# Filler matmuls on the tensor engine around gating, ranking and the first expert gather

A Trainium2 kernel in raw Bass, reviewed for correctness before it was run.

## The reference

~~~python
import numpy as np
import jax
import jax.numpy as jnp
def _softmax(x, axis=-1):
    return jax.nn.softmax(x, axis=axis)
def _gelu(x):
    return jax.nn.gelu(x, approximate=True)
def _silu(x):
    return jax.nn.silu(x)
def _sigmoid(x):
    return jax.nn.sigmoid(x)
def _layernorm(x, axis=-1, eps=1e-05):
    m = jnp.mean(x, axis=axis, keepdims=True)
    v = jnp.var(x, axis=axis, keepdims=True)
    return (x - m) / jnp.sqrt(v + eps)
def _scatter_add(tgt, idx, src, axis=0):
    return tgt.at[idx].add(src)
def _segment_sum(src, seg, n):
    return jax.ops.segment_sum(src, seg, n)
kernel_name = 'mk_perceiver_d1_seqx_r2_d69334'
def setup_inputs(seed: int=0):
    np.random.seed(seed)
    _w = jnp.asarray
    def _rec_inputs():
        import jax
        import jax.numpy as jnp
        _rk = jax.random.key(seed)
        x = -0.0002928 + 1 * jax.random.normal(jax.random.fold_in(_rk, 1), (32, 32, 512), jnp.float32)
        _lenS = 32 - jax.random.randint(jax.random.fold_in(_rk, 7), (32,), 0, max(1, 32 // 4) + 1, jnp.int32)
        _lenS2 = 257 - jax.random.randint(jax.random.fold_in(_rk, 8), (32,), 0, max(1, 257 // 4) + 1, jnp.int32)
        _ctx_1024P = jax.random.normal(jax.random.fold_in(_rk, 11), (32, 16, 512), jnp.float32)
        _ctx_1024c = jax.random.dirichlet(jax.random.fold_in(_rk, 511), 0.3 * jnp.ones((16,), jnp.float32), (32, 257))
        _ctx_1024t = jnp.einsum('bsk,bkd->bsd', _ctx_1024c, _ctx_1024P)
        _ctx_1024t = _ctx_1024t * jax.lax.rsqrt(jnp.mean(jnp.square(_ctx_1024t)) + 1e-12) * 0.953939
        ctx_1024 = -1.39393e-06 + 0.999914 * (_ctx_1024t + 0.3 * jax.random.normal(jax.random.fold_in(_rk, 611), (32, 257, 512), jnp.float32))
        _validS = jnp.arange(32)[None, :] < _lenS[:, None]
        _validS2 = jnp.arange(257)[None, :] < _lenS2[:, None]
        _causal = jnp.tril(jnp.ones((32, 32), dtype=bool))
        mask_1x1xSxS2_ik0 = jnp.where(jnp.broadcast_to(_validS2[0:1, None, None, :], (1, 1, 32, 257)), 0, 1).astype(jnp.int32)
        return (x, ctx_1024, mask_1x1xSxS2_ik0)
    x, ctx_1024, mask_1x1xSxS2_ik0 = _rec_inputs()
    def _L0_xattn_setup():
        import jax, jax.numpy as jnp
        import numpy as np
        B, S, D, H = (2, 1024, 512, 16)
        DK = D // H
        key = jax.random.key(seed)
        ks = jax.random.split(key, 12)
        std = 1.0 / np.sqrt(D)
        inp = {'query': jax.random.normal(ks[0], (B, S, D), jnp.float32), 'key': jax.random.normal(ks[1], (B, S, D), jnp.float32), 'value': jax.random.normal(ks[2], (B, S, D), jnp.float32), 'mask': jnp.tril(jnp.ones((S, S), jnp.int32))[None, None, :, :], 'Wq': jax.random.normal(ks[3], (D, D), jnp.float32) * std, 'bq': jax.random.normal(ks[4], (D,), jnp.float32) * std, 'Wk': jax.random.normal(ks[5], (D, D), jnp.float32) * std, 'bk': jax.random.normal(ks[6], (D,), jnp.float32) * std, 'Wv': jax.random.normal(ks[7], (D, D), jnp.float32) * std, 'bv': jax.random.normal(ks[8], (D,), jnp.float32) * std, 'Wo': jax.random.normal(ks[9], (D, D), jnp.float32) * std, 'bo': jax.random.normal(ks[10], (D,), jnp.float32) * std}
        return inp
    _L0_xattn_all = _L0_xattn_setup()
    _L0_xattn_in = {k: v for k, v in _L0_xattn_all.items() if k in ('Wq', 'bq', 'Wk', 'bk', 'Wv', 'bv', 'Wo', 'bo')}
    del _L0_xattn_all
    def _L0_attn_setup():
        import jax, jax.numpy as jnp
        import numpy as np
        D = 512
        def _bind(a, b):
            return jnp.fft.irfft(jnp.fft.rfft(a, axis=-1) * jnp.fft.rfft(b, axis=-1), n=a.shape[-1], axis=-1)
        def _unbind(s, q):
            return jnp.fft.irfft(jnp.fft.rfft(s, axis=-1) * jnp.conj(jnp.fft.rfft(q, axis=-1)), n=q.shape[-1], axis=-1)
        key = jax.random.key(seed)
        ks = jax.random.split(key, 7)
        scale = 1.0 / np.sqrt(D)
        x = jax.random.normal(ks[0], (4, 2048, D), dtype=jnp.float32)
        Wq = jax.random.normal(ks[1], (D, D), dtype=jnp.float32) * scale
        Wk = jax.random.normal(ks[2], (D, D), dtype=jnp.float32) * scale
        Wv = jax.random.normal(ks[3], (D, D), dtype=jnp.float32) * scale
        bq = jnp.zeros((D,), jnp.float32)
        bk = jnp.zeros((D,), jnp.float32)
        bv = jnp.zeros((D,), jnp.float32)
        return {'x': x, 'Wq': Wq, 'bq': bq, 'Wk': Wk, 'bk': bk, 'Wv': Wv, 'bv': bv}
    _L0_attn_all = _L0_attn_setup()
    _L0_attn_in = {k: v for k, v in _L0_attn_all.items() if k in ('Wq', 'bq', 'Wk', 'bk', 'Wv', 'bv')}
    del _L0_attn_all
    def _L0_ffn_setup():
        import jax, jax.numpy as jnp
        import numpy as np
        D = 512
        H = 2048
        E = 8
        B, N = (2, 1024)
        key = jax.random.key(seed)
        ks = jax.random.split(key, 5)
        x = jax.random.normal(ks[0], (B, N, D), dtype=jnp.float32)
        W1 = jax.random.normal(ks[1], (E, D, H), dtype=jnp.float32) / np.sqrt(D)
        W2 = jax.random.normal(ks[2], (E, H, D), dtype=jnp.float32) / np.sqrt(H)
        Wg = jax.random.normal(ks[3], (D, E), dtype=jnp.float32) / np.sqrt(D)
        bg = jax.random.normal(ks[4], (E,), dtype=jnp.float32) * 0.01
        return {'x': x, 'W1': W1, 'W2': W2, 'Wg': Wg, 'bg': bg}
    _L0_ffn_all = _L0_ffn_setup()
    _L0_ffn_in = {k: v for k, v in _L0_ffn_all.items() if k in ('W1', 'W2', 'Wg', 'bg')}
    del _L0_ffn_all
    return {'x': x, 'ctx_1024': ctx_1024, 'mask_1x1xSxS2_ik0': mask_1x1xSxS2_ik0, 'L0_xattn_Wq': _L0_xattn_in['Wq'], 'L0_xattn_bq': _L0_xattn_in['bq'], 'L0_xattn_Wk': _L0_xattn_in['Wk'], 'L0_xattn_bk': _L0_xattn_in['bk'], 'L0_xattn_Wv': _L0_xattn_in['Wv'], 'L0_xattn_bv': _L0_xattn_in['bv'], 'L0_xattn_Wo': _L0_xattn_in['Wo'], 'L0_xattn_bo': _L0_xattn_in['bo'], 'L0_attn_Wq': _L0_attn_in['Wq'], 'L0_attn_bq': _L0_attn_in['bq'], 'L0_attn_Wk': _L0_attn_in['Wk'], 'L0_attn_bk': _L0_attn_in['bk'], 'L0_attn_Wv': _L0_attn_in['Wv'], 'L0_attn_bv': _L0_attn_in['bv'], 'L0_ffn_W1': _L0_ffn_in['W1'], 'L0_ffn_W2': _L0_ffn_in['W2'], 'L0_ffn_Wg': _L0_ffn_in['Wg'], 'L0_ffn_bg': _L0_ffn_in['bg']}
def reference(x, ctx_1024, mask_1x1xSxS2_ik0, L0_xattn_Wq, L0_xattn_bq, L0_xattn_Wk, L0_xattn_bk, L0_xattn_Wv, L0_xattn_bv, L0_xattn_Wo, L0_xattn_bo, L0_attn_Wq, L0_attn_bq, L0_attn_Wk, L0_attn_bk, L0_attn_Wv, L0_attn_bv, L0_ffn_W1, L0_ffn_W2, L0_ffn_Wg, L0_ffn_bg):
    import jax
    import jax.numpy as jnp
    def _L0_xattn_ref(query, key, value, mask, Wq, bq, Wk, bk, Wv, bv, Wo, bo):
        import jax, jax.numpy as jnp
        import numpy as np
        B, S, D, H = (2, 1024, 512, 16)
        DK = D // H
        b = query.shape[0]
        Q = query @ Wq.T + bq
        K = key @ Wk.T + bk
        V = value @ Wv.T + bv
        Q = Q.reshape(b, -1, H, DK).transpose(0, 2, 1, 3)
        K = K.reshape(b, -1, H, DK).transpose(0, 2, 1, 3)
        V = V.reshape(b, -1, H, DK).transpose(0, 2, 1, 3)
        scores = jnp.einsum('bhqd,bhkd->bhqk', Q, K) / jnp.sqrt(jnp.float32(DK))
        scores = jnp.where(mask == 0, -jnp.inf, scores)
        weights = jax.nn.softmax(scores, axis=-1)
        attn = jnp.einsum('bhqk,bhkd->bhqd', weights, V)
        attn = attn.transpose(0, 2, 1, 3).reshape(b, -1, D)
        return attn @ Wo.T + bo
    def _L0_attn_ref(x, Wq, bq, Wk, bk, Wv, bv):
        import jax, jax.numpy as jnp
        import numpy as np
        D = 512
        def _bind(a, b):
            return jnp.fft.irfft(jnp.fft.rfft(a, axis=-1) * jnp.fft.rfft(b, axis=-1), n=a.shape[-1], axis=-1)
        def _unbind(s, q):
            return jnp.fft.irfft(jnp.fft.rfft(s, axis=-1) * jnp.conj(jnp.fft.rfft(q, axis=-1)), n=q.shape[-1], axis=-1)
        q = jnp.einsum('bsd,de->bse', x, Wq) + bq
        k = jnp.einsum('bsd,de->bse', x, Wk) + bk
        v = jnp.einsum('bsd,de->bse', x, Wv) + bv
        x_k = _bind(k, v)
        s = jnp.sum(x_k, axis=1, keepdims=True)
        out = _unbind(s, q)
        return out
    def _L0_ffn_ref(x, W1, W2, Wg, bg):
        import jax, jax.numpy as jnp
        import numpy as np
        D = 512
        H = 2048
        E = 8
        B, N = (2, 1024)
        b, n, d = x.shape
        e = Wg.shape[1]
        xf = x.reshape(b * n, d)
        logits = xf @ Wg + bg
        one_hot = jax.nn.one_hot(jnp.argmax(logits, axis=-1), e, dtype=x.dtype)
        h = jax.nn.gelu(jnp.einsum('td,edh->eth', xf, W1), approximate=True)
        y = jnp.einsum('eth,ehd->etd', h, W2)
        out = jnp.einsum('etd,te->td', y, one_hot)
        return out.reshape(b, n, d)
    x = x + _L0_xattn_ref(_layernorm(x, axis=-1), ctx_1024, ctx_1024, mask_1x1xSxS2_ik0, L0_xattn_Wq, L0_xattn_bq, L0_xattn_Wk, L0_xattn_bk, L0_xattn_Wv, L0_xattn_bv, L0_xattn_Wo, L0_xattn_bo)
    x = x + _L0_attn_ref(_layernorm(x, axis=-1), L0_attn_Wq, L0_attn_bq, L0_attn_Wk, L0_attn_bk, L0_attn_Wv, L0_attn_bv)
    x = x + _L0_ffn_ref(_layernorm(x, axis=-1), L0_ffn_W1, L0_ffn_W2, L0_ffn_Wg, L0_ffn_bg)
    return x
_drawn_inputs = setup_inputs
def setup_inputs(seed=0):
    import zlib
    import numpy as np
    out = dict(_drawn_inputs(seed))
    spreads = {'L0_attn_bq': (0.0, 0.1), 'L0_attn_bk': (0.0, 0.1), 'L0_attn_bv': (0.0, 0.1)}
    factors = {'L0_xattn_bk': 64.0,
     'L0_ffn_W1': 57.772,
     'L0_ffn_W2': 48.014,
     'L0_ffn_Wg': 51.044,
     'L0_ffn_bg': 64.0}
    for name, (base, spread) in spreads.items():
        noise = np.random.default_rng([zlib.crc32(name.encode()), seed]).standard_normal(out[name].shape)
        drawn = base * np.exp(spread * noise) if base else spread * noise
        out[name] = jnp.asarray(drawn.astype(out[name].dtype))
    for name, factor in factors.items():
        out[name] = (out[name] * factor).astype(out[name].dtype)
    return out
~~~

## The kernel before

This version passed the check below.

Parts that the change does not touch are left out, as marked.

~~~python
from contextlib import ExitStack
from itertools import count
import concourse.bass as bass
from concourse import mybir
F32 = mybir.dt.float32
F16 = mybir.dt.float16
I32 = mybir.dt.int32
U32 = mybir.dt.uint32
ALU = mybir.AluOpType
ACT = mybir.ActivationFunctionType
AX_X = mybir.AxisListType.X
P = 128
B, S, D = 32, 32, 512
L = 257
H = 16
DK = D // H
KC = D // P
HC = P // DK
T = B * S
NT = T // P
PB = 2
STEPS = B // PB
EARLY_STEPS = 8
BIAS_TILES = {2: (0, 1), 4: (2, 3), 6: (4, 5), 7: (6, 7)}
LAST_ROWS = 4 * PB * (D // P)
LM = 256
PAIRS = PB * KC
P_BLOCKS = 2 * KC * LM // P + 1
E, FF = 8, 2048
FC = FF // P
CAP = 160
CB = CAP - P
ROUNDS = -(-T // CAP)
PIECES = 8
NF = D // 2
HT = NT // 2
EPS = 1e-5
SX = 2.0 ** 8
SW = 2.0 ** 12
SK = 2.0 ** 6
SP_ = 2.0 ** 12
SF = 2.0 ** 8
SG = 2.0 ** 6
S2 = 2.0 ** 7
SH = 2.0 ** 3
NEG = -1e30
ISD = 1.0 / (float(DK) ** 0.5)
def perceiver_block(nc, i, out):
    ctx = ExitStack()
    with ctx:
        def sem(name):
            return ctx.enter_context(nc.semaphore(name))
        KB = 1024
        arena = ctx.enter_context(nc.sbuf_tensor("arena", [P, 204 * KB // 4], F32))
        banks = [ctx.enter_context(nc.psum_tensor(f"bank{n}", [P, 512], F32)) for n in range(8)]
        BA, BB, BC, BD, BE, BF, BG, BH = banks
        PROJ_BANKS = (BA, BB, BE)
        SCORE_BANKS = (BC, BD, BF, BH)
        HALF = P // 2
        TR_BANKS = (BE, BF, BG, BH)
        FOLD_BANKS = (BC, BA, BD, BB)
        H_BANKS = (BA, BB, BE, BF)
        FIRST_BANKS = (BG, BH, BA, BB)
# ... lines 64 to 173 left out
        W_HALF = 4 * KB
# ... lines 175 to 200 left out
        PW = KC * 512
        PIECE = 8 * KB
# ... lines 203 to 214 left out
        piece_at = [wo_off, wo_off + PIECE, wo_off + 2 * PIECE, after_spec,
                    wf_off, wf_off + PIECE, wf_off + 2 * PIECE, dft_off]
        w_hl = [[view(at + n * PIECE // 2, [PW], F16) for n in range(2)] for at in piece_at]
        l2_f = xhat1
        l2_hl = [[view(wk_off + (half * 2 + n) * 4 * KB, [HT, D], F16) for n in range(2)] for half in range(2)]
# ... lines 220 to 238 left out
        gate_landed l2_shift l2_normal x2_stored l2_stored x_rows_landed own_done xt_ps ids_ps wg_split l2_hi l2_lo lt_ps lt_done logits_ps onehot_done rank_ps count_ps routed
        e_landed0 e_landed1 e_landed2 e_landed3 e_landed4 e_landed5 e_landed6 e_landed7 e_hi e_lo perm_done first_ps xs_done h_ps gelu_done h_hi h_lo
        y_ps y_done yt_ps y_out ids_done rows_landed scattered ranks_moved""".split()
        s = {n: sem(n) for n in names}
# ... lines 243 to 245 left out
        def mixing_of(st):
            return divmod(st - 2, 2) if 2 <= st < 8 else None
        def from_zero(count):
            return max(count, 0) if isinstance(count, int) else count
        def lnT_tile(n, t):
            return lnT[n][:, :, t * P:(t + 1) * P]
# ... lines 252 to 257 left out
        def _(sp):
# ... lines 259 to 322 left out
            for k in range(PIECES - 1):
                sp.wait_ge(s["e_lo"], from_zero(k - 3))
                load_piece(0, 0, k)
            l2_rows = i["l2_dram"].rearrange("(h t p) (n d) -> h n p t d", h=2, p=P, n=2)
            for half in range(2):
                sp.wait_ge(s["l2_lo"], half * HT + HT)
                for n in range(2):
                    sp.dma_start(l2_rows[half, n], l2_hl[half][n]).then_inc(s["l2_stored"], 16)
            sp.wait_ge(s["e_lo"], PIECES - 4)
            load_piece(0, 0, PIECES - 1)
            sp.wait_ge(s["x2_done"], NT)
            sp.dma_start(i["x2_dram"].rearrange("(t p) d -> p t d", p=P), x_tok).then_inc(s["x2_stored"], 16)
            for k in range(PIECES):
                if k < 4:
                    sp.wait_ge(s["e_lo"], k + 5)
                if k == 4:
                    sp.wait_ge(s["l2_stored"], 64)
                    sp.wait_ge(s["xs_done"], 2)
                load_piece(1, 1, k)
            def expert_pieces(n, e):
                for k in range(PIECES):
                    sp.wait_ge(s["e_lo"], n * PIECES + (k - 7))
                    load_piece(n, e, k)
            with sp.Fori(2, E) as e:
# ... lines 347 to 353 left out
        def _(pool):
# ... lines 355 to 409 left out
            def attention_rows(m):
# ... lines 411 to 415 left out
                last.then_inc(s["att_copied"], 1)
            def step(st, nxt=True):
                last_values(st)
                if not is_first(st):
# ... lines 420 to 481 left out
            pool.wait_ge(s["l2_stored"], 64)
            round_(0, True)
            pool.wait_ge(s["routed"], 1)
            with pool.If(pool.value_load(more_rounds[0:1, 0:1], min_val=0, max_val=1) > 0):
# ... lines 486 to 488 left out
        def _(act):
# ... lines 490 to 503 left out
            for n in range(KC * 2):
# ... lines 505 to 510 left out
                c = n % KC
                a.activation(q_f[n % 2], (BC, BD)[n % 2][:], ACT.Identity, bias=bq_scaled[:, c:c + 1],
                             scale=1.0 / SW).then_inc(s["q_f32"], 1)
                if n == 4:
# ... lines 515 to 533 left out
            def fold_hi(n):
                act.wait_ge(s["fold_ps"], n + 1)
                hi(wf[n // KC][0][:, n % KC, :], FOLD_BANKS[n % 4][:], SF / (SW * SW)).then_inc(s["fold_hi"], 1)
            def step(st, par, landed, cur=True, prev=True, nxt=True, mixing=None):
                n0 = st * 8
                def k_hi(c):
# ... lines 540 to 600 left out
            def piece_hi(n, k):
                at = piece_stage(n, k)
                act.wait_ge(s[f"e_landed{at}"], piece_landed(n, k))
                hi(w_hl[k][0], e_stage[at], SG if k < 4 else S2).then_inc(s["e_hi"], 1)
            tokens_hi(ln1T_tile, NT, 0)
            act.wait_ge(s["abias_done"], 1)
# ... lines 607 to 616 left out
            for n, (m, c, half) in enumerate(SPEC_ORDER):
                if n == 6:
                    tokens_hi(ln1T_tile, NT, 1)
                act.wait_ge(s["spec_ps"], n + 1)
                a.activation(spec[m][half][:, c, :], (BC, BD)[n % 2][:], ACT.Identity,
                             bias=dft_bias[:, c, m:m + 1], scale=1.0 / (SX * SF)).then_inc(s["spec_done"], 1)
                if n in EARLY_PIECES:
# ... lines 624 to 645 left out
            for k in range(4, PIECES - 1):
                piece_hi(0, k)
            def expert(n, prev=True, nxt=True):
                for k in range(FC // 2):
                    act.wait_ge(s["h_ps"], n * 8 + k + 1)
# ... lines 651 to 661 left out
                for c in range(KC):
                    act.wait_ge(s["y_ps"], n * 4 + c + 1)
                    if c == 0 and prev:
                        act.wait_ge(s["yt_ps"], n)
                    hi(yT[:, c, :], (BC, BD)[c % 2][:, 0:CAP], 1.0 / (S2 * SH)).then_inc(s["y_done"], 1)
                    if nxt and c < KC - 1:
                        piece_hi(n + 1, 4 + c)
# ... lines 669 to 681 left out
        def _(dve):
            v = nc.vector
            chain = count(1)
            def lo(dst, src, scale, h):
                return v.scalar_tensor_tensor(dst, src, scale, h, ALU.mult, ALU.subtract)
# ... lines 687 to 777 left out
            def fold_lo(n):
                dve.wait_ge(s["fold_hi"], n + 1)
                lo(wf[n // KC][1][:, n % KC, :], FOLD_BANKS[n % 4][:], SF / (SW * SW), wf[n // KC][0][:, n % KC, :]
                   ).then_inc(s["fold_free"], 1)
            def step(st, par, cur=True, prev=True, nxt=True, mixing=None):
                n0 = st * 8
                def k_lo(c):
# ... lines 785 to 899 left out
            def piece_lo(n, k):
                dve.wait_ge(s["e_hi"], n * 8 + k + 1)
                lo(w_hl[k][1], e_stage[piece_stage(n, k)], SG if k < 4 else S2, w_hl[k][0]).then_inc(s["e_lo"], 1)
            rr, ii, ri, ir = (bind_sums[:, n] for n in range(4))
            a1, a2, b2 = (lhs_bind[:, n] for n in range(3))
# ... lines 905 to 1019 left out
            dve.wait_ge(s["rank_ps"], 1)
            v.scalar_tensor_tensor(slot_of, BD[:, 0:NT * E].rearrange("p (t e) -> p t e", e=E), 1.0, onehot16,
                                   ALU.add, ALU.mult).then_inc(s["chain_dve"], 1)
            dve.wait_ge(s["chain_dve"], next(chain))
# ... lines 1024 to 1048 left out
            def rows_out(n):
# ... lines 1050 to 1052 left out
                v.tensor_tensor(y_rows[1], BF[0:CB, :], x2_rows[1], ALU.add).then_inc(s["y_out"], 1)
            def expert(n, prev=True, nxt=True, first=False):
                for k in range(FC // 2):
                    dve.wait_ge(s["h_hi"], n * 8 + k + 1)
# ... lines 1057 to 1073 left out
            def round_(r, first):
# ... lines 1075 to 1098 left out
                rows_out(r * E + (E - 1))
            round_(0, True)
            dve.wait_ge(s["routed"], 1)
            with dve.If(dve.value_load(more_rounds[0:1, 0:1], min_val=0, max_val=1) > 0):
                with dve.Fori(1, ROUNDS) as r:
                    v.tensor_scalar(own_rank, own_rank, -float(CAP), None, ALU.add).then_inc(s["ranks_moved"], 1)
                    dve.wait_ge(s["scattered"], r * (32 * E))
                    dve.wait_ge(s["ranks_moved"], r)
                    round_(r, False)
        @block.tensor
        def _(pe):
            m = nc.tensor
            def product(out_ap, pairs):
                pairs = list(pairs)
                for n, (w, x) in enumerate(pairs):
                    last = m.matmul(out_ap, w, x, start=(n == 0), stop=(n == len(pairs) - 1))
                return last
            def split_product(out_ap, w, x, wi, xi):
                return product(out_ap, [(u[wi(c)], z[xi(c)]) for c in range(KC) for u, z in hl_passes(w, x)])
            def transpose_tokens(base, src, half):
                for t in range(half * HT, (half + 1) * HT):
                    pe.wait_ge(s["ln_out"], base + t + 1)
                    pe.wait_ge(s["tr_free"], from_zero(base + t - 3))
                    for c in range(KC):
                        last = m.transpose(TR_BANKS[t % 4][:, c * P:(c + 1) * P], src[:, t, c * P:(c + 1) * P], ident)
                    last.then_inc(s["tr_ps"], 1)
            def queries(ns):
                for n in ns:
                    half, c = divmod(n, KC)
                    pe.wait_ge(s["q_f32"], from_zero(n - 1))
                    split_product((BC, BD)[n % 2][:], wq, lnT,
                                  lambda k: (slice(None), k, slice(c * P, (c + 1) * P)),
                                  lambda k: (slice(None), k, slice(half * D, (half + 1) * D))).then_inc(s["q_ps"], 1)
            pe.wait_ge(s["ident_landed"], 16)
            transpose_tokens(0, xhat0, 0)
            pe.wait_ge(s["w_hi"], 1)
            pe.wait_ge(s["tr_hi"], HT)
            for n in range(2):
                for k in range(KC):
                    m.matmul((BC, BD)[n][:], wq[0][:, k, n * P:(n + 1) * P], lnT[0][:, k, 0:D], start=(k == 0), stop=False)
            pe.wait_ge(s["tr_free"], HT)
            pe.wait_ge(s["w_lo"], 1)
            for n in range(2):
                for k in range(KC):
                    for u, z in ((0, 1), (1, 0)):
                        last = m.matmul((BC, BD)[n][:], wq[u][:, k, n * P:(n + 1) * P], lnT[z][:, k, 0:D],
                                        start=False, stop=(k == KC - 1 and u == 1))
                last.then_inc(s["q_ps"], 1)
            queries(range(2, 3))
            transpose_tokens(0, xhat0, 1)
            queries(range(3, KC))
            pe.wait_ge(s["tr_free"], NT)
            queries(range(KC, 2 * KC))
            pe.wait_ge(s["w_lo"], 3)
            pe.wait_ge(s["ctxl_split"], 2)
            for c in range(KC):
                last = split_product(BE[:, c * B:(c + 1) * B], wk, ctxl,
                                     lambda k: (slice(None), k, slice(c * P, (c + 1) * P)),
                                     lambda k: (slice(None), k, slice(None)))
            last.then_inc(s["last_ps"], 1)
            split_product(BF[0:B, :], ctxl, wv, lambda k: (slice(None), k, slice(None)),
                          lambda k: (slice(None), k, slice(None))).then_inc(s["last_ps"], 1)
            pe.wait_ge(s["w_lo"], 4)
            split_product(BG[:], bv_bc, wo, lambda k: (slice(None), k, slice(None)),
                          lambda k: (slice(None), k, slice(None))).then_inc(s["bias_ps"], 1)
            def fold(n):
                mm, c = divmod(n, KC)
                if n in (0, 2):
                    pe.wait_ge(s["s_free"], STEPS * 8 - (n == 0))
                if n in (1, 3):
                    pe.wait_ge(s["proj_free"], STEPS * 8 - (n == 1))
                pe.wait_ge(s["fold_free"], from_zero(n - 3))
                for parity in range(2):
                    last = product(FOLD_BANKS[n % 4][:, parity * NF:(parity + 1) * NF],
                                   [(u[:, k, c * P:(c + 1) * P], z[:, parity, k, :]) for k in range(2)
                                    for u, z in hl_passes(wt[mm][parity], dft)])
                last.then_inc(s["fold_ps"], 1)
            def context_chunk(st, z, k):
                if isinstance(st, int):
                    return ctx_hl[st % 2][z][:, k, :]
                return ctx_all[:, bass.ds(st % 2 * 2 + z, 1), k, :].rearrange("p a x -> p (a x)")
            def step(st, cur=True, prev=True):
                n0 = st * 8
                if cur:
                    ctx_now = [[context_chunk(st, z, k) for k in range(KC)] for z in range(2)]
                def k_proj(c):
                    if cur:
                        pe.wait_ge(s["proj_free"], from_zero(n0 + (-1, 0, -2, 1)[c]))
                        product(proj_bank(c)[:], [(wk[u][:, k, c * P:(c + 1) * P], ctx_now[z][k]) for k in range(KC)
                                                  for u, z in ((0, 0), (0, 1), (1, 0))]).then_inc(s["proj_ps"], 1)
                    else:
                        fold(2 * c)
                        fold(2 * c + 1)
                def v_proj(t):
                    if cur:
                        pe.wait_ge(s["proj_free"], n0 + 2 + t)
                        product(proj_bank(KC + t)[:], [(ctx_now[u][k][:, t * P:(t + 1) * P], wv[z][:, k, :])
                                                       for k in range(KC) for u, z in ((0, 0), (0, 1), (1, 0))]
                                ).then_inc(s["proj_ps"], 1)
                    else:
                        fold(8 + t)
                def attention(b):
                    for c in range(KC):
                        pairs = [(v_hl[u][:, b * 2 + kt, c * P:(c + 1) * P], pT[b][:, (z * KC + c) * 2 + kt, :])
                                 for kt in range(2) for u, z in ((0, 0), (0, 1), (1, 0))]
                        pairs.append((vl_cur[:, b * KC + c, :], pT[b][:, P_BLOCKS - 1, :]))
                        cols = slice((c * PB + b) * S, (c * PB + b + 1) * S)
                        for n, (w, x) in enumerate(pairs):
                            for r in range(HC):
                                own = slice(r * DK, (r + 1) * DK)
                                at = (r + 2 * (c % 2)) % HC
                                last = m.matmul(BG[own, cols], w[:, own], x[:, at * S:(at + 1) * S],
                                                start=(n == 0), stop=(n == len(pairs) - 1))
                    last.then_inc(s["pv_ps"], 1)
                def scores(b):
                    for c in range(0, KC, 2):
                        pe.wait_ge(s["s_free"], from_zero(n0 + b * KC + c - 2))
                        pe.sem_inc(s["pe_waits"], 1)
                        tiles = [(c + odd, r, (r + odd) % 2) for odd in range(2) for r in range(2)]
                        for n, (u, z) in enumerate(hl_passes(q_bd, kT)):
                            for cc, r, at in tiles:
                                rows = slice(r * HALF, (r + 1) * HALF)
                                last = m.matmul(SCORE_BANKS[cc][at * HALF:(at + 1) * HALF, 0:L + 1], u[rows, cc, b, :],
                                                z[rows, cc, b, :], start=(n == 0), stop=(n == 2))
                        last.then_inc(s["s_ps"], 2)
                if cur:
                    pe.wait_ge(s["split_lo"], st + 1)
                k_proj(0)
                k_proj(1)
                if not prev:
                    pe.wait_ge(s["last_lo"], 2)
                k_proj(2)
                k_proj(3)
                if prev:
                    pe.wait_ge(s["vl_ready"], st)
                    pe.wait_ge(s["pv_free"], from_zero(st * 2 - 2))
                    for b in range(PB):
                        pe.wait_ge(s[f"pt_landed{b}"], st * 16)
                        attention(b)
                if cur:
                    pe.wait_ge(s["q_ready"], st + 1)
                    pe.wait_ge(s["proj_free"], n0 + 4)
                    scores(0)
                v_proj(0)
                v_proj(1)
                if cur:
                    scores(1)
                v_proj(2)
                v_proj(3)
            step(0, prev=False)
            with pe.Fori(1, STEPS) as st:
                step(st)
            pe.wait_ge(s["wt_lo"], 6)
            pe.wait_ge(s["dft_landed"], 32)
            step(STEPS, cur=False)
            pe.wait_ge(s["ab_split"], 3)
            pe.wait_ge(s["pv_free"], STEPS * PB)
            for c in range(KC):
                parity, part = divmod(c, 2)
                last = product(BG[:, c * 4:(c + 1) * 4],
                               [(z[:, parity, k, part * P:(part + 1) * P], u[:, parity, k, :]) for k in range(2)
                                for u, z in hl_passes(ab, dft)])
            last.then_inc(s["abias_ps"], 1)
            pe.wait_ge(s["att_copied"], STEPS)
            for t in range(NT):
                pe.wait_ge(s["x1_done"], from_zero(t - 3))
                if t == 2:
                    pe.wait_ge(s["fold_free"], 3 * KC)
                split_product((BE, BF, BA, BB)[t % 4][:], attT, wo,
                              lambda k: (slice(None), k, slice(t * P, (t + 1) * P)),
                              lambda k: (slice(None), k, slice(None))).then_inc(s["wo_ps"], 1)
                if t == NT - 2:
                    pe.wait_ge(s["abias_done"], 1)
                    pe.wait_ge(s["x1_done"], HT + 2)
                    transpose_tokens(NT, xhat1, 0)
            pe.wait_ge(s["x1_done"], NT)
            pe.wait_ge(s["tr_free"], NT + HT)
            def spectra(ns):
                for n in ns:
                    mm, c, half = SPEC_ORDER[n]
                    pe.wait_ge(s["spec_done"], from_zero(n - 1))
                    split_product((BC, BD)[n % 2][:], wf[mm], ln1T[half],
                                  lambda k: (slice(None), k, slice(c * P, (c + 1) * P)),
                                  lambda k: (slice(None), k, slice(None))).then_inc(s["spec_ps"], 1)
            def back(t, parity):
                pe.wait_ge(s["x2_done"], from_zero(t - 3))
                pe.wait_ge(s["unbound"], 2 * (t // HT) + parity + 1)
                return product((BA, BB, BE, BF)[t % 4][:, parity * NF:(parity + 1) * NF],
                               [(spec[1][t // HT][:, c, t % HT * P:(t % HT + 1) * P], idft[:, c, :])
                                for c in (2 * parity, 2 * parity + 1)])
            def gate_transpose(t):
                pe.wait_ge(s["l2_lo"], t + 1)
                pe.wait_ge(s["lt_done"], from_zero(t - 1))
                bank = (BG, BH)[t % 2][:].bitcast(F16)
                for n in range(2):
                    for c in range(KC):
                        slot = n * KC + c
                        last = m.transpose(bank[:, slot * P:(slot + 1) * P], l2_tile(n, t)[:, c * P:(c + 1) * P], ident16)
                last.then_inc(s["lt_ps"], 1)
            def gate(t):
                pe.wait_ge(s["lt_done"], t + 1)
                return product(BC[:, t * E:(t + 1) * E],
                               [(l2T[:, t, u, c, :], wg_hl[z][:, c, :]) for c in range(KC)
                                for u, z in ((0, 0), (0, 1), (1, 0))])
            spectra(range(6))
            transpose_tokens(NT, xhat1, 1)
            spectra(range(6, 12))
            pe.wait_ge(s["tr_free"], 2 * NT)
            spectra(range(12, 18))
            pe.wait_ge(s["idft_landed"], 16)
            for t in range(HT):
                for parity in range(2):
                    last = back(t, parity)
                last.then_inc(s["irfft_ps"], 1)
            spectra(range(18, 24))
            for t in range(HT):
                gate_transpose(t)
            for t in range(HT, NT):
                back(t, 0)
            for t in range(HT, NT):
                back(t, 1).then_inc(s["irfft_ps"], 1)
            pe.wait_ge(s["wg_split"], 2)
            pe.wait_ge(s["spec_done"], 24)
            for t in range(HT):
                gate(t)
            gate_transpose(HT)
            gate_transpose(HT + 1)
            gate_transpose(HT + 2)
            gate(HT)
            gate_transpose(HT + 3)
            for t in range(HT + 1, NT):
                last = gate(t)
            last.then_inc(s["logits_ps"], 1)
            pe.wait_ge(s["onehot_done"], 1)
            m.matmul(BD[:, 0:NT * E], tri16, onehot16.rearrange("p t e -> p (t e)"), start=True, stop=False)
            for k in range(NT - 1):
                last = m.matmul(BD[:, (k + 1) * E:NT * E].rearrange("p (t e) -> p t e", e=E), ones16,
                                onehot16[:, k:k + 1, :].broadcast_to((P, NT - 1 - k, E)), start=False, stop=(k == NT - 2))
            last.then_inc(s["rank_ps"], 1)
            product(BE[:, 0:E], [(ones16, onehot16[:, k, :]) for k in range(NT)]).then_inc(s["count_ps"], 1)
            def first_gather():
                pe.wait_ge(s["perm_done"], 2)
                for c in range(KC):
                    for z in range(2):
                        last = product(FIRST_BANKS[c][:, z * CAP:(z + 1) * CAP],
                                       [(l2_tile(z, t)[:, c * P:(c + 1) * P], perm[:, t, :]) for t in range(NT)])
                    last.then_inc(s["first_ps"], 1)
            def slot_ids(r):
                pe.wait_ge(s["own_done"], 1)
                pe.wait_ge(s["perm_done"], 2 * r + 4)
                product(BH[:, 0:2 * E], [(perm[:, t, 0:P], own_ids[:, t].rearrange("p e n -> p (e n)"))
                                         for t in range(NT)])
                product(BH[0:CB, 2 * E:4 * E], [(perm[:, t, P:CAP], own_ids[:, t].rearrange("p e n -> p (e n)"))
                                                for t in range(NT)]).then_inc(s["ids_ps"], 1)
            def token_transposes(n):
                pe.wait_ge(s["x_rows_landed"], n * 32)
                for part, (lo_, hi_) in enumerate(((0, P), (P, CAP))):
                    for z in range(2):
                        bank = (BG, BH)[z][:].bitcast(F16)
                        for c in range(KC):
                            last = m.transpose(bank[:, c * CAP + lo_:c * CAP + hi_],
                                               x_rows[part][:, z * D + c * P:z * D + (c + 1) * P],
                                               ident16[0:hi_ - lo_, 0:hi_ - lo_])
                last.then_inc(s["xt_ps"], 1)
            def rows(n):
                pe.wait_ge(s["y_out"], n)
                for c in range(KC):
                    pe.wait_ge(s["y_done"], n * 4 + c + 1)
                    m.transpose(BE[:, c * P:(c + 1) * P], yT[:, c, 0:P], ident)
                    last = m.transpose(BF[0:CB, c * P:(c + 1) * P], yT[:, c, P:CAP], ident)
                last.then_inc(s["yt_ps"], 1)
            def expert(n, prev=True, nxt=True, first=False):
                pe.wait_ge(s["xs_done"], n * 2 + 2)
                for k in range(FC // 2):
                    pe.wait_ge(s["e_lo"], n * 8 + k // 2 + 1)
                    pe.wait_ge(s["gelu_done"], from_zero(n * 8 + k - 3))
                    if k == 2:
                        pe.wait_ge(s["y_out"], from_zero(n - 1))
                    for f in range(2):
                        at = (2 * k + f) % 4 * P
                        w = [z.rearrange("p (c f) -> p c f", c=KC) for z in w_hl[k // 2]]
                        last = product(H_BANKS[k % 4][:, f * CAP:(f + 1) * CAP],
                                       [(w[u][:, c, at:at + P], xs[:, z, c, :]) for c in range(KC)
                                        for u, z in ((0, 0), (0, 1), (1, 0))])
                    last.then_inc(s["h_ps"], 1)
                    if first and k == 1:
                        slot_ids(0)
                for c in range(KC):
                    pe.wait_ge(s["e_lo"], n * 8 + 5 + c)
                    pe.wait_ge(s["y_done"], from_zero(n * 4 + c - 1))
                    w = [z.rearrange("p (f d) -> p f d", f=FC) for z in w_hl[4 + c]]
                    for f in range(FC):
                        if c == 0 and f % 2 == 0:
                            pe.wait_ge(s["h_lo"], n * 8 + f // 2 + 1)
                        for u, z in ((0, 0), (0, 1), (1, 0)):
                            last = m.matmul((BC, BD)[c % 2][:, 0:CAP], w[u][:, f, :], hid_hl[z][:, f, :],
                                            start=(f == 0 and u + z == 0), stop=(f == FC - 1 and u == 1))
                    last.then_inc(s["y_ps"], 1)
                    if c == 0:
                        if prev:
                            pe.wait_ge(s["gelu_done"], n * 8 + 8)
                            rows(n - 1)
                        if nxt:
                            token_transposes(n + 1)
            def round_(r, first=False):
                if first:
                    first_gather()
                else:
                    slot_ids(r)
                    token_transposes(r * E)
                expert(r * E, prev=False, first=first)
                with pe.Fori(1, E - 1) as e:
                    expert(r * E + e)
                expert(r * E + (E - 1), nxt=False)
                rows(r * E + (E - 1))
            round_(0, True)
            with pe.If(pe.value_load(more_rounds[0:1, 0:1], min_val=0, max_val=1) > 0):
                with pe.Fori(1, ROUNDS) as r:
                    round_(r)
SPEC_ORDER = [(m, 2 * a + r, h) for h in range(2) for a in range(2) for m in (1, 2, 0) for r in range(2)]
EARLY_PIECES = (1, 7, 13, 19)
LN_GROUPS = [range(HT), range(HT, NT)] * 2 + [range(HT), range(HT, HT + 2), range(HT + 2, NT)]
def host_constants():
    import numpy as np
    n = np.arange(D)
    f = np.concatenate([np.arange(0, NF, 2), np.arange(1, NF, 2)])
    ang = 2 * np.pi * ((n[:, None] * f[None, :]) % D) / D
    h = NF // 2
    fwd = np.concatenate([np.cos(ang)[:, :h], -np.sin(ang)[:, :h], np.cos(ang)[:, h:], -np.sin(ang)[:, h:]], 1)
    fwd[:, h] = np.where(n % 2, -1.0, 1.0)
    inv = fwd.T * (2.0 / D)
    inv[0] /= 2
    inv[h] /= 2
    fs = fwd[:NF] * SW
    hi = fs.astype(np.float16)
    dft16 = np.stack([hi, (fs - hi).astype(np.float16)])
    def chunks(a):
        return np.ascontiguousarray(a.reshape(KC, P, -1).swapaxes(0, 1))
    return {
        "dft16": np.ascontiguousarray(dft16.reshape(2, 2, P, 2, NF).transpose(0, 2, 3, 1, 4)),
        "idft": chunks(inv[:, :NF].astype(np.float32)),
        "ident": np.eye(P, dtype=np.float32),
        "ident16": np.eye(P, dtype=np.float16),
        "own_head": np.tile(np.repeat(np.eye(2, dtype=np.float32), DK, 0), (2, 1)),
        "slot_iota": np.tile(np.arange(1, CAP + 1, dtype=np.float32), (P, 1)),
        "tri16": np.triu(np.ones((P, P), np.float16), 1),
        "ones16": np.ones((P, P), np.float16),
        "rank_order": np.tile(np.arange(E, 0, -1, dtype=np.float32), (P, 1)),
        "tok_ids": np.stack([np.arange(T), np.arange(T) - 2 * T], 1).reshape(NT, P, 2).swapaxes(0, 1).astype(np.float16),
        "id_offset": np.tile(np.array([0, 2 * T], np.float32), (P, 1)),
        "diag": np.tile(np.eye(PAIRS, dtype=np.float32), (LAST_ROWS // PAIRS, 1)),
    }
def lay_out(x, ctx_1024, mask_1x1xSxS2_ik0, L0_xattn_Wq, L0_xattn_bq, L0_xattn_Wk, L0_xattn_bk, L0_xattn_Wv,
            L0_xattn_bv, L0_xattn_Wo, L0_xattn_bo, L0_attn_Wq, L0_attn_bq, L0_attn_Wk, L0_attn_bk, L0_attn_Wv,
            L0_attn_bv, L0_ffn_W1, L0_ffn_W2, L0_ffn_Wg, L0_ffn_bg):
    import numpy as np
    a = np.asarray
    def chunks(w):
        return np.ascontiguousarray(a(w).reshape(KC, P, -1).swapaxes(0, 1))
    def column(b):
        return np.ascontiguousarray(a(b).reshape(KC, P).T)
    c = a(ctx_1024)
    main = c[:, :LM].reshape(STEPS, PB, LM, KC, P).transpose(0, 4, 3, 1, 2).reshape(STEPS, P, KC, PB * LM)
    last = c[:, LM].reshape(B, KC, P).transpose(2, 1, 0)
    zero = np.zeros_like(a(L0_attn_bq))
    return {
        "x_t": np.ascontiguousarray(a(x).reshape(NT, P, D).swapaxes(0, 1)),
        "ctx_t": np.ascontiguousarray(main), "ctx_last": np.ascontiguousarray(last),
        "mask": np.ascontiguousarray(a(mask_1x1xSxS2_ik0).reshape(S, L)),
        "wq_t": chunks(a(L0_xattn_Wq).T), "wk_t": chunks(a(L0_xattn_Wk).T), "wv_t": chunks(a(L0_xattn_Wv).T),
        "wo_t": chunks(a(L0_xattn_Wo).T),
        "bq": column(L0_xattn_bq), "bk": column(L0_xattn_bk), "bv": column(L0_xattn_bv), "bo": a(L0_xattn_bo),
        "awt": np.stack([chunks(a(w).T).reshape(P, 2, 2, D) for w in (L0_attn_Wq, L0_attn_Wk, L0_attn_Wv)]),
        "wg": chunks(L0_ffn_Wg), "bg": a(L0_ffn_bg),
        "w1": np.ascontiguousarray(a(L0_ffn_W1).reshape(E, KC, P, 4, 512).transpose(0, 3, 2, 1, 4)).reshape(E * 4, P, -1),
        "w2": np.ascontiguousarray(a(L0_ffn_W2).reshape(E, FC, P, KC, P).transpose(0, 3, 2, 1, 4)).reshape(E * 4, P, -1),
        "ab": chunks(np.stack([a(L0_attn_bq), a(L0_attn_bk), a(L0_attn_bv), zero], 1)).reshape(P, 2, 2, 4),
    }
def kernel(**inputs):
    import numpy as np
    import concourse.bacc as bacc
    from concourse.bass_utils import run_bass_kernel_spmd
    nc = bacc.Bacc("TRN2", target_bir_lowering=False, num_devices=1)
    arrays = {**lay_out(**inputs), **host_constants()}
    i = {n: nc.dram_tensor(f"in_{n}", a.shape, mybir.dt.from_np(a.dtype), kind="ExternalInput").ap()
         for n, a in arrays.items()}
    i["vlast_dram"] = nc.dram_tensor("vlast_dram", (2, B, D), F16, kind="Internal").ap()
    i["l2_dram"] = nc.dram_tensor("l2_dram", (T, 2 * D), F16, kind="Internal").ap()
    i["x2_dram"] = nc.dram_tensor("x2_dram", (T, D), F32, kind="Internal").ap()
    out = nc.dram_tensor("out", (B, S, D), F32, kind="ExternalOutput").ap()
    perceiver_block(nc, i, out)
    r = run_bass_kernel_spmd(nc, [{f"in_{n}": a for n, a in arrays.items()}], core_ids=[0])
    return r.results[0]["out"]
~~~

## The change

The change keeps the tensor engine active through the stretch where it mostly waits for other engines: gate transposes, logits, one-hot and rank work, and the wait for the permutation. `keep_busy(count)` issues matmuls whose product nobody uses, from the already loaded first expert piece `w_hl[0][0]` into bank `BD`. Seven narrower ones open `first_gather`, in the half of `BD` that holds no ranks. The aim is to keep the PE clock from dropping before the expert matmuls begin.

~~~diff
--- before.py
+++ after.py
@@ -1299,8 +1299,11 @@
                 pe.wait_ge(s["lt_done"], t + 1)
                 return product(BC[:, t * E:(t + 1) * E],
                                [(l2T[:, t, u, c, :], wg_hl[z][:, c, :]) for c in range(KC)
                                 for u, z in ((0, 0), (0, 1), (1, 0))])
+            def keep_busy(count):
+                for _ in range(count):
+                    m.matmul(BD[:], w_hl[0][0][:, 0:P], w_hl[0][0][:, 0:D], start=True, stop=True)
             spectra(range(6))
             transpose_tokens(NT, xhat1, 1)
             spectra(range(6, 12))
             pe.wait_ge(s["tr_free"], 2 * NT)
@@ -1320,24 +1323,30 @@
             pe.wait_ge(s["wg_split"], 2)
             pe.wait_ge(s["spec_done"], 24)
             for t in range(HT):
                 gate(t)
+            pe.wait_ge(s["e_lo"], 1)
+            keep_busy(18)
             gate_transpose(HT)
             gate_transpose(HT + 1)
+            keep_busy(7)
             gate_transpose(HT + 2)
             gate(HT)
             gate_transpose(HT + 3)
             for t in range(HT + 1, NT):
                 last = gate(t)
             last.then_inc(s["logits_ps"], 1)
+            keep_busy(6)
             pe.wait_ge(s["onehot_done"], 1)
             m.matmul(BD[:, 0:NT * E], tri16, onehot16.rearrange("p t e -> p (t e)"), start=True, stop=False)
             for k in range(NT - 1):
                 last = m.matmul(BD[:, (k + 1) * E:NT * E].rearrange("p (t e) -> p t e", e=E), ones16,
                                 onehot16[:, k:k + 1, :].broadcast_to((P, NT - 1 - k, E)), start=False, stop=(k == NT - 2))
             last.then_inc(s["rank_ps"], 1)
             product(BE[:, 0:E], [(ones16, onehot16[:, k, :]) for k in range(NT)]).then_inc(s["count_ps"], 1)
             def first_gather():
+                for _ in range(7):
+                    m.matmul(BD[:, D // 2:D], w_hl[0][0][:, 0:P], w_hl[0][0][:, 0:D // 2], start=True, stop=True)
                 pe.wait_ge(s["perm_done"], 2)
                 for c in range(KC):
                     for z in range(2):
                         last = product(FIRST_BANKS[c][:, z * CAP:(z + 1) * CAP],
~~~

## The check

The check is the build for the chip, then a run in the instruction-level simulator with its race detector on. The run must end, and the outputs must be finite and agree with the reference within bounds. The ways it can end:

A. it passes
B. a data race: two accesses to the same memory (SBUF, PSUM or DRAM) that nothing orders, a PSUM bank conflict among them
C. a semaphore race: a wait that different increments can meet, or an increment or clear that is not ordered with a wait and can change what the wait sees
D. deadlock or hang: instructions wait on each other for ever, whether the build finds the cycle, the simulator stops, or the run times out
E. NaN or inf turns up in an output or on the way
F. wrong values: finite, but they differ from the reference by more than the check allows
G. a read of memory that was never written or still holds another tile's data, or an access out of bounds
H. the build refuses the kernel: no space, an operand or instruction that the hardware rules do not allow, or a check of the builder such as low-precision accumulation
I. the chip stops the program with an error

## The review, before the run

**Operand `w_hl[0][0]`.** ACT writes it in `piece_hi(0, 0)`. `piece_lo` waits `e_hi >= n * 8 + k + 1` and then increments `e_lo`. The new `pe.wait_ge(s["e_lo"], 1)` therefore covers the write. The next writer is the hi half of expert 1's piece 0, inside ACT's `expert(0)`. That follows `h_ps`, which PE raises after all the filler. Safe.

**Shapes and values.** The weights are [128,128] f16 and the moving operand [128,512] f16. The output is 512 fp32, exactly one bank; in `first_gather` it is 256 columns. Scaled W1 is about 163 in standard deviation, so the sums stay finite.

**The new wait.** Only `piece_lo` increments `e_lo`. SP already needs `e_lo >= 1` to load piece 4, and ACT converts piece 0 during the spectra. A deadlock would need DVE to place `piece_lo(0, 0)` after a wait that needs PE work behind the new wait, such as its logits wait. Those lines are hidden, but the early schedule makes that unlikely.

**`BD` in `keep_busy(18)`, `(7)` and `(6)`.** The latest earlier users of `BD` are the spectra, which ACT drains. `pe.wait_ge(s["spec_done"], 24)` stands before the filler. The gates write `BC`, the gate transposes `BG`/`BH`, and `back` uses `BA`, `BB`, `BE`, `BF`. After `logits_ps`, DVE reads `BC`, not `BD`. Safe.

**Rank accumulation.** The filler sets written-bits across `BD`. The first rank matmul has `start=True` over all of `0:NT * E` (64 columns), so the bits are cleared and the data overwritten. Later rank matmuls stay inside those columns. Values are unaffected.

**`BD` in `first_gather`: the place to trust least.** The PE order is now:
- rank matmuls into `BD[:, 0:64]`, then `rank_ps`;
- eight count matmuls into `BE`;
- seven matmuls into `BD[:, D // 2:D]`;
- only then `pe.wait_ge(s["perm_done"], 2)`.

On `rank_ps`, DVE runs `v.scalar_tensor_tensor(slot_of, BD[:, 0:NT * E]...)`, which reads `BD` on all 128 partitions.

Nothing on PE between `rank_ps` and the filler waits for DVE. The last DVE signal PE took is `onehot_done`, which precedes the rank. `perm_done` would order the read, but it comes after the filler. So a PE write and a DVE read of bank `BD`, in all four quadrants, are unordered.

The columns are disjoint, 0–63 against 256–511, so the ranks are not overwritten. That does not help: the Trainium skill's PSUM page says a collision is per bank and 32-partition quadrant, and that different columns of one bank still collide. The eight short count matmuls give DVE some time but no ordering.

The old code put the count in `BE` while DVE reads the ranks in `BD`. The new half-bank choice is the first visible place where PE writes a bank another engine may be reading. `BF`, idle by then, or a move of the filler behind a DVE signal that follows the `slot_of` read, would avoid it.

**Later uses of `BD`.** Expert 0's `y` for `c == 1` writes `BD[:, 0:CAP]` after `perm_done` and `xs_done`, so DVE's rank read is over. Later rounds skip `first_gather`. Safe.

**Residual doubt.** The detector might compare PSUM accesses by bytes, or only by simulated overlap in time. In either case the disjoint columns or the count matmuls could hide the conflict.

Chances: A 19, B 72, C 1, D 3, E 0.5, F 1, G 1, H 1.5, I 1.

Forecast: B

## The result

The version failed with a data race.

~~~text
PsumBankConflict: PSUM bank conflict (core 0): DVE READ(bank3) and the earlier PE WRITE(bank3) both use PSUM bank 3, partitions 0-31, and nothing orders them: the earlier instruction is PE instruction #6918 and engine DVE is only synchronized with PE instructions through #6903. Two engines may not access one 2048-byte PSUM bank within the same 32-partition quadrant at the same time, reads included and whether or not their bytes overlap (here partitions 0-127 on PE and 0-127 on DVE): the bank is one single-ported RAM per partition and the hardware does not arbitrate. On trn2 the NEFF runs to completion and NRT reports TRAINIUM_NC_ERROR_TYPE_PSUM_COLLISION (NRT_EXEC_COMPLETED_WITH_ERR, code 1004), a colliding read can return corrupted data and a colliding Activation or DVE write is mostly dropped; measured for every pairing of a PE write, an Activation read or write and a DVE read or write in one block, clean across quadrants and across banks. Order the two with a semaphore wait, or put them on different banks. (neuron-cc's scheduler fences such pairs, in a pass concourse does not run; Tile serializes the accesses to each PSUM bank.)
Prior Instruction I-6648 :  PE Matmult out=[dt.float32@bank3_set+256:[[512, 128], [1, 256]]] in=[dt.float16@arena_set+30720:[[104448, 128], [1, 256]], dt.float16@arena_set+30720:[[104448, 128], [1, 128]]] start_tensor_calc=True stop_tensor_calc=True tile_size=(128, 128) tile_position=(0, 0) 
Current Instruction I-3970 : DVE TensorScalarPtr wait:S[rank_ps]>=1 out=[dt.float32@arena_set+6472:[[52224, 128], [1, 64]]] in=[dt.float32@bank3_set:[[512, 128], [1, 64]], 1, dt.float16@arena_set+13072:[[104448, 128], [1, 64]]] op0=AluOpType.add reverse0=False op1=AluOpType.mult reverse1=False apply_transpose=False is_tensor_scalar_addr=False is_scalar_tensor_tensor=True is_tensor_tensor_scan=False negate_second_output=False  update:S[chain_dve]++1
~~~

## The repair

A later version passed the same check. Against the failing version:

~~~diff
--- before.py
+++ after.py
@@ -1339,19 +1339,19 @@
             pe.wait_ge(s["onehot_done"], 1)
             m.matmul(BD[:, 0:NT * E], tri16, onehot16.rearrange("p t e -> p (t e)"), start=True, stop=False)
             for k in range(NT - 1):
                 last = m.matmul(BD[:, (k + 1) * E:NT * E].rearrange("p (t e) -> p t e", e=E), ones16,
                                 onehot16[:, k:k + 1, :].broadcast_to((P, NT - 1 - k, E)), start=False, stop=(k == NT - 2))
             last.then_inc(s["rank_ps"], 1)
             product(BE[:, 0:E], [(ones16, onehot16[:, k, :]) for k in range(NT)]).then_inc(s["count_ps"], 1)
             def first_gather():
                 for _ in range(7):
-                    m.matmul(BD[:, D // 2:D], w_hl[0][0][:, 0:P], w_hl[0][0][:, 0:D // 2], start=True, stop=True)
+                    m.matmul(BC[:], w_hl[0][0][:, 0:P], w_hl[0][0][:, 0:D], start=True, stop=True)
                 pe.wait_ge(s["perm_done"], 2)
                 for c in range(KC):
                     for z in range(2):
                         last = product(FIRST_BANKS[c][:, z * CAP:(z + 1) * CAP],
                                        [(l2_tile(z, t)[:, c * P:(c + 1) * P], perm[:, t, :]) for t in range(NT)])
                     last.then_inc(s["first_ps"], 1)
             def slot_ids(r):
                 pe.wait_ge(s["own_done"], 1)
                 pe.wait_ge(s["perm_done"], 2 * r + 4)
~~~

## Why

**The lines.** `first_gather` opens with seven matmuls into `BD[:, D // 2:D]`, placed before `pe.wait_ge(s["perm_done"], 2)`. Just before, PE has filled the ranks in `BD[:, 0:NT * E]` and raised `rank_ps`. DVE then waits for `rank_ps >= 1` and reads `BD[:, 0:NT * E]` in the `slot_of` instruction.

**What the message names.** `banks` is unpacked as BA to BH, so bank 3 is `BD`. The PE output `bank3_set+256:[[512, 128], [1, 256]]` is columns 256–511 on all 128 partitions, which is the new filler. The DVE input `bank3_set:[[512, 128], [1, 64]]` is columns 0–63, since NT * E = 8 * 8 = 64. It carries `wait:S[rank_ps]>=1` and updates `chain_dve`, as the `slot_of` line does.

**The order on PE.**
1. One rank matmul with `tri16` and seven with `ones16`; the last raises `rank_ps`.
2. Eight count matmuls into `BE` (NT = 8).
3. Seven filler matmuls into `BD`.
4. The wait on `perm_done`.

The tool says DVE is synchronized through PE instruction #6903, while the write is #6918. The gap is 15, which equals 8 count matmuls plus 7 fillers. So #6903 fits the last rank matmul, and #6918 fits the seventh filler.

**Why nothing orders them.** DVE's wait covers PE's work up to `rank_ps`, and the fillers come later. In the other direction, the last signal PE took before them is `onehot_done`, which precedes the rank matmuls and so cannot show that their result was read. The wait that by the data flow would show it, `perm_done`, stands after the fillers; the lines that raise it are left out. The columns are disjoint, but the tool judges by bank and 32-partition quadrant, "whether or not their bytes overlap".

**The repair.** The repair has one changed line: the filler target becomes `BC[:]`, and the moving operand widens from `D // 2` to `D` columns. Moving to `BC` is the cure. `BC` held the gate logits. DVE's one-hot work follows them, and PE has passed `pe.wait_ge(s["onehot_done"], 1)` before the ranks and therefore before the filler. The next visible use of `BC` is expert 0's `y` for `c == 0`, also written by PE, with `start=True`. ACT reads that only after `y_ps`. In the printed lines no other engine then has an outstanding access to `BC`, and the later version passes. The conflicting access is gone, so this is a real cure and does more than quiet the checker.

**What has nothing to do with it.** The wider operand is not needed for the cure: half of `BC` would be ordered in the same way (not run). The repair leaves `keep_busy(18)`, `(7)` and `(6)` in `BD`. They stand before the rank matmuls on PE, so DVE's `rank_ps` wait covers them, and `spec_done >= 24` precedes them. The new `e_lo` wait is also unchanged.

**Not settled.** The DVE lines that read the logits are left out, so their order before `onehot_done` rests on the data dependency and on the passing run. Whether `BF`, or a filler placed after the `perm_done` wait, would also pass was not run. The message does not say how far apart in time the two accesses fell.

## On a chip

It can do harm on a chip: the Trainium skill's PSUM page reports that a PE write and a VectorE read in one bank and quadrant, disjoint columns included, raise `PSUM_COLLISION` when they coincide, and that colliding reads mostly return wrong data. Here that read supplies the ranks behind `slot_of`, so tokens could be assigned wrong slots. Whether the two accesses actually coincide depends on timing, and no chip run is shown.

## The review in hindsight

The review was right, in both the letter and the place. The deciding step was listing PE's order after the ranks and observing that "Nothing on PE between `rank_ps` and the filler waits for DVE", then noting that `perm_done` "comes after the filler". It did not let the disjoint columns 0–63 and 256–511 excuse the pair, because the hazard is per bank and quadrant.

One supporting claim went further than the code allows. "The new half-bank choice is the first visible place where PE writes a bank another engine may be reading" was not established bank by bank, and many DVE and ACT lines are left out. The conclusion did not need it.

Its residual doubt, that the detector might compare bytes or only overlap in simulated time, is the doubt it names beside its 19 on A. The tool's text answers the first half directly. For the second, it reports a missing ordering, not an overlap in time.

## What to carry to other kernels

When matmuls whose result nobody uses are added, treat their output as a real PSUM write: find the last read or write of that bank on every other engine, and the wait on PE that proves that access is over. Check also that the bank holds no open accumulation group and no result still to be read that the filler would disturb. Choosing unused columns of a bank is no protection, since the Trainium skill's PSUM page places the collision at bank and 32-partition quadrant. Check on which side of that wait the filler stands: code put in front of a wait to fill the waiting time may run before the signal that would have ordered it.
